# A change to a kernel

A Trainium2 kernel in raw Bass. Each change is traced through the code before it is run; then its result is given, and at the end why.

## The inputs

The reference program's inputs, by name, type and shape:

~~~text
x: float32 [64, 32, 512]
ctx_768: float32 [64, 257, 384]
L0_xattn_Wq: float32 [512, 1024]
L0_xattn_Wk: float32 [384, 1024]
L0_xattn_Wv: float32 [384, 1024]
L0_xattn_Wo: float32 [1024, 512]
L0_xattn_bo: float32 [512]
L0_attn_Wq: float32 [512, 1024]
L0_attn_Wk: float32 [512, 1024]
L0_attn_Wv: float32 [512, 1024]
L0_attn_Wo: float32 [1024, 512]
L0_attn_rel_bias_emb: float32 [32, 16]
L0_ffn_clip_x: float32 [1]
L0_ffn_clip_down: float32 [1]
L0_ffn_w_gate: float32 [1408, 512]
L0_ffn_w_up: float32 [1408, 512]
L0_ffn_w_down: float32 [512, 1408]
~~~

## The kernel

This version passes the check below. Parts that the changes do not touch are left out, as marked.

~~~python
from contextlib import ExitStack
import concourse.bass as bass
import numpy as np
from concourse import mybir
ALU = mybir.AluOpType
ACT = mybir.ActivationFunctionType
F32 = mybir.dt.float32
F32R = mybir.dt.float32r
BF16 = mybir.dt.bfloat16
I32 = mybir.dt.int32
AX_X = mybir.AxisListType.X
P = 128
EPS = 1e-5
# ... lines 14 to 86 left out
def self_units(group_chunks):
# ... lines 88 to 90 left out
    for s in range(4):
        for j in range(8):
            if j:
                u.append((("Q", s, j), ("q0", "q1")[j % 2]))
            if j:
                u += [(("SC", s, j - 1, par), ("s0", "s1")[par]) for par in range(2)]
            u.append((("K", s, j), ("o0", "o1")[j % 2]))
            if j in CHUNK_AT and CHUNK_AT.index(j) < group_chunks[s]:
                u += [(("GUT", chunk), "t1")] if chunk < 11 else [(("DT", chunk - 11, 0), "t1"), (("DT", chunk - 11, 1), "t0")]
                chunk += 1
        u.append((("V2", s, 0, 0), "q0"))
        u += [(("SC", s, 7, par), ("s0", "s1")[par]) for par in range(2)]
        u += [(("V2", s, 0, 1), "q1"), (("V2", s, 1, 0), "q0"), (("V2", s, 1, 1), "q1")]
        for i in range(4):
            u += [(("A2", s, i, b), ("s0", "s1", "o0", "o1")[b]) for b in range(4)]
            if i == 0:
                u.append((("V2", s, 2, 0), "q0"))
            if i == 1:
# ... lines 109 to 120 stand in the diff
    return [(("XQ", 0), "q0"), (("XQ", 1), "q1")]
def gate_up_units(last=False):
    u = [((w, i), (("s0", "s1", "t0"), ("o0", "o1", "t1"))[w == "U"][i % 3]) for i in range(11) for w in "GU"]
    return u + (x_units() if not last else [])
def down_units():
    u = []
    for n in range(4):
        u += [(("DN", n, m), (("q0", "q1", "t0", "t1"), ("s0", "s1", "o0", "o1"))[n % 2][m]) for m in range(4)]
    u.append((("DN", 3, 4), "q0"))
# ... lines 130 to 136 left out
def build_kernel(nc, x, ctx_768, Wq, Wk, Wv, Wo, bo, a_Wq, a_Wk, a_Wv, a_Wo, rel_emb, clip_x, clip_down,
                 w_gate, w_up, w_down, out):
    NB, SQ, D = x.shape
    SK, DC = ctx_768.shape[1:]
    INNER = Wq.shape[1]
    HEADS, DH = 16, 64
    assert INNER == HEADS * DH and SQ == 32 and SK == 2 * P + 1
    TOK = NB * SQ
    TILES = TOK // P
    KD, KC, KI = D // P, DC // P, INNER // P
# ... lines 147 to 156 left out
    x1_dram = out_rows
    ctx = ExitStack()
    with ctx:
        def sem(name):
            return ctx.enter_context(nc.semaphore(name))
# ... lines 162 to 170 left out
        zero, minus_half = constants[:, 0:1], constants[:, 4:8]
# ... lines 172 to 175 left out
        X_BUFS = sb.where["x_two"]
        x_out4 = nc.alloc_sbuf_tensor_at("x_out4", [P, 4, D], F32, offset=X_BUFS)
        group_stats = sb("group_stats", [P, 4, 6], F32)
        group_ln = sb("group_ln", [P, 6, 4], F32)
        tiny = sb("tiny", [P, 16], F32)
        clips = sb("clips", [P, 2], F32)
        xmax = sb("xmax", [P, TILES], F32)
        PHASES = sb.at
        GROUP = 4
        GROUPS = TILES // GROUP
# ... lines 186 to 238 left out
        w2_raw, w2_low, w2_high = {}, {}, {}
# ... lines 240 to 257 left out
        w_stage = nc.alloc_sbuf_tensor_at("w_stage", [P, 2, D], F32, offset=spare.at)
        wd_stage = spare("wd_stage", [P, HID], F32)
        w_nat = nc.alloc_sbuf_tensor_at("w_nat", [P, 2, D], BF16, offset=spare.at)
        wd_nat = spare("wd_nat", [P, HID], BF16)
        w_turned = spare("w_turned", [P, FC, P], BF16)
        aT2 = sb("aT2", [P, 2, KI, P], F32R)
        assert spare.at <= sb.at
        bias = sb("bias", [P, HEADS, SQ], F32)
        x_res2 = sb("x_res2", [P, D], F32)
        assert sb.at == CT0_AT
        xnT2 = sb("xnT2", [P, 2, KD, GROUP, P], F32R)
        mx2 = sb("mx2", [P, GROUP, HEADS], F32)
        sum2 = sb("sum2", [P, HEADS], F32)
        wrow = sb("wrow", [P, 8], F32)
        out_stats = sb("out_stats", [P, GROUP, 6], F32)
        out_ln = sb("out_ln", [P, 6, GROUP], F32)
# ... lines 274 to 279 stand in the diff
        wd_dram = nc.dram_tensor("down_turned", [KD, P, HID], BF16, kind="Internal").ap()
        wgu_dram = nc.dram_tensor("gate_up_turned", [FC, P, 2 * KD * P], BF16, kind="Internal").ap()
        x2_all = nc.alloc_sbuf_tensor_at("x2_all", [P, TILES, D], F32, offset=PHASES)
        sb = Places(nc, PHASES)
        xn3_all = sb("xn3_all", [P, TILES, D], F32)
# ... lines 285 to 289 left out
        row = sb("row", [P, D], F32)
# ... lines 291 to 295 left out
        x_stage = spare("x_stage", [P, 4, D], F32)
# ... lines 297 to 312 left out
        s_xres = sem("x_res_loaded")
# ... lines 314 to 331 left out
        s_x3 = sem("x_normed_for_ffn")
# ... lines 333 to 368 left out
        s_rden = sem("inverse_sum_ready")
        s_scaled = sem("probs_scaled_by_act")
        s_normed = sem("probs_scaled_by_dve")
        s_ln2 = sem("output_norm_step")
        s_wgu = sem("gate_up_chunk_stored")
# ... lines 374 to 379 stand in the diff
            out = {b: 0 for b in BANKS}
            for units, times in lists:
                for b, n in numbered(units)[1].items():
                    out[b] += n * times
            return out
        class Stage:
            def __init__(self, start, sections):
                self.sections, self.end = {}, dict(start)
                for name, units, t0, turns in sections:
                    places, per = numbered(units)[0], total((units, 1))
                    at = {b: self.end[b] - per[b] * t0 for b in BANKS}
# ... lines 391 to 590 left out
        def pe_cross_tile(pe, t, section):
            begun, more = section != "first", section != "last"
# ... lines 593 to 633 left out
        def act_high(act, place, out, in_):
            ps, _ = full(act, place)
            nc.scalar.activation(out, in_(ps), ACT.Copy).then_inc(copied[place[0]], 1)
# ... lines 637 to 648 left out
        def act_group_qk(act, s, j):
            wait_slot(act, s, j)
            for c in range(KC):
                ps, free = full(act, project(("QK", s, j, c, 0)))
                nc.scalar.activation(staged[:, j % 4, :, 0, c * P:(c + 1) * P], tokens_of(ps), ACT.Copy).then_inc(free, 1)
# ... lines 654 to 657 left out
        def act_start_weights(act, r):
# ... lines 659 to 661 left out
            if r:
                ps, free = full(act, project(("RT",)))
                nc.scalar.activation(flat(rem_all[:]), ps[:, 0:KC * NB], ACT.Copy).then_inc(free, 1)
        def act_qk_high(act, t, rg):
            act.wait_ge(s_qraw, 16 * t + 16)
            nc.scalar.activation(qk[:, 0, rg, :, :, :].rearrange("p c b (h q) -> p h (c b) q", h=4),
                                 raw[:, :, rg, :].rearrange("p h (a q) -> p h a q", q=SQ), ACT.Copy).then_inc(s_qhi, 1)
# ... lines 669 to 718 left out
        def act_cross_tile(act, t, section):
            begun, more = section != "first", section != "last"
# ... lines 721 to 786 left out
        def dve_low(dve, place, split, out, high, in_):
            bk, _ = place
            dve.wait_ge(copied[bk], split[1] + 1)
            nc.vector.tensor_tensor(out, in_(bank[bk]), high.bitcast(F32), ALU.subtract).then_inc(drained[bk], 1)
        def project_low(dve, unit, out, high, in_):
            dve_low(dve, project(unit), SPLIT1(unit, 0, "project"), out, high, in_)
        class Chain:
            def __init__(self, dve, done, counter=s_dve):
                self.dve, self.done, self.n, self.counter = dve, done, 0, counter
            def step(self, ins):
                ins.then_inc(self.counter, 1)
                self.n += 1
            def link(self, ins):
                self.step(ins)
                self.dve.wait_ge(self.counter, self.done + self.n)
# ... lines 802 to 816 left out
        def pool_first_self_norm(pool):
            G = nc.gpsimd
            mean, var = (first_self[:, 0:2 * GROUP].rearrange("p (t a) -> p t a", a=2)[:, :, k] for k in range(2))
            wide, root = (first_self[:, k * GROUP:(k + 1) * GROUP] for k in (2, 3))
            pool.wait_ge(s_lnp, steps_before(GROUPS) + FIRST_SELF_STEPS)
            G.tensor_scalar(wide, var, EPS, None, ALU.add).then_inc(s_root, 1)
            pool.wait_ge(s_root, 1)
            G.tensor_tensor(root, wide, minus_half, ALU.pow).then_inc(s_root, 1)
            pool.wait_ge(s_root, 2)
            for i in range(GROUP):
                G.tensor_scalar(x_in2[:, i, :], x_in2[:, i, :], mean[:, i:i + 1], root[:, i:i + 1], ALU.subtract,
                                ALU.mult).then_inc(s_xp, 1)
# ... lines 829 to 837 left out
        def rsqrt_of(ch, stats, ln, tiles):
# ... lines 839 to 841 left out
            mean, spread, var, half, r, y = (ln[:, i, tiles] for i in range(6))
# ... lines 843 to 859 left out
        def dve_group_norm(dve, s, x, out):
            for i in range(GROUP):
                nc.vector.tensor_scalar(out[:, i, :], x[:, i, :], group_ln[:, 0, i:i + 1], group_ln[:, 4, i:i + 1],
                                        ALU.subtract, ALU.mult).then_inc(s_xp, 1)
# ... lines 864 to 867 left out
        def dve_group_q(dve, s, j):
            bk, _ = project(("Q", s, j))
            dve.wait_ge(copied[bk], SPLIT1(("Q", s, j), 0, "project")[1] + 1)
            nc.vector.scalar_tensor_tensor(flat(qT[:, 1, j, :, :]), bank[bk][:], QSCALE, flat(qT[:, 0, j, :, :]).bitcast(F32),
                                           ALU.mult, ALU.subtract).then_inc(drained[bk], 1)
        def dve_group_qk(dve, s, j):
            wait_slot(dve, s, j)
            for c in range(KC):
                ps, free = full(dve, project(("QK", s, j, c, 1)))
                nc.vector.tensor_copy(staged[:, j % 4, :, 1, c * P:(c + 1) * P], tokens_of(ps)).then_inc(free, 1)
        def dve_wq_low(dve, h):
            part = WQ_PARTS[h]
            dve.wait_ge(s_wqhi, h + 1)
            nc.vector.tensor_tensor(wq[:, 1, :, part], wq_raw[:, :, part], wq[:, 0, :, part].bitcast(F32),
                                    ALU.subtract).then_inc(s_wqlo, 1)
# ... lines 883 to 886 left out
        def dve_qk_low(dve, t, rg, section=None):
# ... lines 888 to 891 left out
            nc.vector.tensor_tensor(part[1], raw[:, :, rg, :].rearrange("p h (a q) -> p h a q", q=SQ), part[0].bitcast(F32),
                                    ALU.subtract).then_inc(s_qlo, 1)
# ... lines 894 to 934 left out
        def dve_wo_low(dve, k):
            dve.wait_ge(s_wohi, k + 1)
            nc.vector.tensor_tensor(wo_quarter(wo_low, k), wo_quarter(wo_raw, k), wo_quarter(wo_high, k).bitcast(F32),
                                    ALU.subtract).then_inc(s_wolo, 1)
# ... lines 939 to 945 left out
        def dve_attended(dve, t, b, m, section):
            if m == 0:
                dve.wait_ge(s_last, 4 * t + b)
            ps, free = full(dve, U1(("PV", b, m), t, section))
            nc.vector.tensor_scalar(oT[:, m, :, (b - 1) % 4, :], ps[:].rearrange("p (s q) -> p s q", q=SQ),
                                    c_last[:, (b - 1) % 2, m:m + 1], None, ALU.add).then_inc(free, 1)
        def dve_x_out(dve, t, section):
            ps, free = full(dve, U1(("WO",), t, section))
            dve.wait_ge(s_xb, t)
            dve.wait_ge(s_out, 16 * t)
            nc.vector.tensor_tensor(x_out[:], ps[:], x_res[:], ALU.add).then_inc(free, 1)
        def dve_cross_tile(dve, t, section):
            begun, more = section != "first", section != "last"
            def row_max(b, rg):
                ps, _ = full(dve, U1(("S", b, rg), t, section))
                nc.vector.tensor_reduce(nmax[:, rg:rg + 1], ps[:, 0:SK], AX_X, ALU.max, negate=True).then_inc(s_max, 1)
# ... lines 962 to 964 left out
            def norm(b, rg):
                dve.wait_ge(s_rden, 16 * t + (4 * b + rg + 1))
                nc.vector.tensor_scalar(probs[b % 2][:, rg, 0:2 * P], probs[b % 2][:, rg, 0:2 * P], rden[:, rg:rg + 1], None,
                                        ALU.mult).then_inc(s_normed, 1)
# ... lines 969 to 1051 left out
        def pool_less_last(pool, t, b):
# ... lines 1053 to 1055 left out
            nc.gpsimd.tensor_tensor(c_raw[i][:], c_raw[i][:], row_, ALU.subtract).then_inc(s_sub, 1)
        def pool_split(pool, t, b, section):
# ... lines 1058 to 1067 left out
            G = nc.gpsimd
            G.tensor_tensor(flat(c_nat[i][:, 0, :, :]), flat(c_raw[i][:]), zero.to_broadcast([P, 2 * DC]),
                            ALU.add).then_inc(s_chi, 1)
            pool.wait_ge(s_chi, 4 * t + (b + 1))
            G.tensor_tensor(c_nat[i][:, 1, :, :], c_raw[i][:], c_nat[i][:, 0, :, :].bitcast(F32),
                            ALU.subtract).then_inc(s_nat, 1)
        def pool_bias(pool, t):
            pool.wait_ge(s_wvo, 32)
            pool.wait_ge(s_xres, 16 * t)
            nc.gpsimd.tensor_tensor(x_res[:], x_res[:], bo_all[:], ALU.add).then_inc(s_xb, 1)
        def pool_qk_low(pool, t, rg):
            pool.wait_ge(s_qhi, 4 * t + (rg + 1))
            part = [qk[:, i, rg, :, :, :].rearrange("p c b (h q) -> p h (c b) q", h=4) for i in range(2)]
            nc.gpsimd.tensor_tensor(part[1], raw[:, :, rg, :].rearrange("p h (a q) -> p h a q", q=SQ),
                                    part[0].bitcast(F32), ALU.subtract).then_inc(s_qlo, 1)
# ... lines 1083 to 1103 left out
        def load_ctx(sp, batch, ahead):
# ... lines 1105 to 1107 left out
            last = keys[:, 2 * P:SK, :].rearrange("a k d -> (a k) d").to_broadcast([P, DC])
            sp.dma_start(last_row[ahead % 2][:], last).then_inc(s_ctx[ahead % 2], 16)
# ... lines 1110 to 1115 left out
        def sp_project_all(sp):
# ... lines 1117 to 1165 left out
            sp.dma_start(bo_all[:], bo.rearrange("(a n) -> a n", a=1).to_broadcast([P, D])).then_inc(s_wvo, 16)
            sp.dma_start(x_res[:], rows(x_rows, 0)).then_inc(s_xres, 16)
# ... lines 1168 to 1170 left out
        def sp_cross_tile(sp, t, section):
            more = section != "last"
# ... lines 1173 to 1189 left out
            sp.dma_start(x_res[:], rows(x_rows, t)).then_inc(s_xres, 16)
# ... lines 1191 to 1203 left out
        def own(unit):
            return U2(unit, 0, "self")
# ... lines 1206 to 1243 left out
        def pe_self_v(pe, s, i, n):
            if (s, i, n) == (0, 0, 0):
                pe.wait_ge(s_wlow, 6)
            ps, done = empty(pe, own(("V2", s, i, n)))
            w = (w2_high["v"], w2_low["v"])
            for k in range(KD):
                for part, moving in PARTS:
                    m = pe.matmul(ps[:], xnT2[:, part, k, i, :], w[moving][:, k, 512 * n:512 * (n + 1)],
                                  start=(k, part, moving) == (0, 0, 0), stop=(k, part) == (KD - 1, 1))
            m.then_inc(done, 1)
        def pe_self_attended(pe, s, i):
            pe.wait_ge(s_pd, GROUP * s + i + 1)
            for n in range(2):
                taken(pe, own(("V2", s, i, n)))
            places = [empty(pe, own(("A2", s, i, b))) for b in range(4)]
            for head in range(HEADS):
                d, j = slice(64 * (head % 2), 64 * (head % 2) + 64), head // 2
                for b in range(4):
                    r = slice(SQ * b, SQ * b + SQ)
                    m = pe.matmul(places[b][0][d, j * SQ:(j + 1) * SQ], v2[i % 2][r, head * DH:(head + 1) * DH],
# ... lines 1264 to 1281 stand in the diff
                for part, chunks in enumerate((range(8), range(8, FC))):
                    ps, done = empty(pe, own(("DT", c - FC, part)))
                    for k in chunks:
                        m = pe.transpose(bf16_blocks(ps, 2 * D)[:, k % 8, :], wd_nat[:, k * P:(k + 1) * P], ident16[:])
                    m.then_inc(done, 1)
                return
            ps, done = empty(pe, own(("GUT", c)))
            for w in range(2):
                for k in range(KD):
                    m = pe.transpose(bf16_blocks(ps, 2 * D)[:, KD * w + k, :], w_nat[:, w, k * P:(k + 1) * P], ident16[:])
# ... lines 1292 to 1296 left out
        def pe_self_all(pe):
            pe.wait_ge(s_id16, 1)
            pe.wait_ge(s_emb, 16 * (KPB + 1))
            ps, done = empty(pe, own(("BIAS",)))
            for k in range(SQ // KPB):
# ... lines 1302 to 1304 left out
            for s in range(GROUPS):
# ... lines 1306 to 1309 left out
                    pe_self_k(pe, s, j)
                    if chunk_at(s, j) is not None:
                        pe_turn_weights(pe, chunk_at(s, j))
                pe_self_v(pe, s, 0, 0)
                pe_self_scores(pe, s, 7)
# ... lines 1315 to 1331 stand in the diff
        def act_self_x(act, s):
            for i in range(GROUP):
                act_high(act, own(("XT", s, i)), xnT2[:, 0, :, i, :], lambda ps: ps[:].rearrange("p (k n) -> p k n", k=KD))
        def act_self_q(act, s, j):
            act_copy(act, own(("Q", s, j)), flat(q2[j % 2][:]))
        def act_self_k(act, s, j):
            act_copy(act, own(("K", s, j)), flat(k2[j % 2][:]))
        def act_self_v(act, s, i, n):
            act_copy(act, own(("V2", s, i, n)), v2[i % 2][:, 512 * n:512 * (n + 1)])
        def head_pairs(ps):
# ... lines 1342 to 1348 stand in the diff
        def act_round_weights(act, c):
            if c > FC:
                for part in range(2):
                    full(act, own(("DT", c - FC - 1, part)))
            elif c:
                full(act, own(("GUT", c - 1)))
# ... lines 1355 to 1367 left out
        def act_self_all(act):
            ps, free = full(act, own(("BIAS",)))
            nc.scalar.activation(bias[:].rearrange("p h k -> p k h"), ps[:].rearrange("p (k h) -> p k h", h=HEADS),
                                 ACT.Copy).then_inc(free, 1)
            for s in range(GROUPS):
# ... lines 1373 to 1382 left out
                act_self_v(act, s, 0, 0)
                act_self_v(act, s, 0, 1)
                act_exp(act, s, 0)
                act.wait_ge(s_wgu, 16 * sum(CHUNKS[:s + 1]))
                act_self_v(act, s, 1, 0)
                act_exp(act, s, 1)
                act_self_v(act, s, 1, 1)
                act_self_attended(act, s, 0)
                act_exp(act, s, 2)
                act_self_v(act, s, 2, 0)
                act_self_v(act, s, 2, 1)
# ... lines 1394 to 1403 stand in the diff
        def own_low(dve, unit, out, high, in_):
            dve_low(dve, own(unit), SPLIT2(unit, 0, "self"), out, high, in_)
        def dve_self_x(dve, s, tiles=range(GROUP)):
            for i in tiles:
                own_low(dve, ("XT", s, i), xnT2[:, 1, :, i, :], xnT2[:, 0, :, i, :],
                        lambda ps: ps[:].rearrange("p (k n) -> p k n", k=KD))
        def dve_self_scores(dve, s, j):
            if (s, j) == (0, 0):
                taken(dve, own(("BIAS",)))
            for par in range(2):
                head = 2 * j + par
                ps, free = full(dve, own(("SC", s, j, par)))
                nc.vector.tensor_tensor(pr2[:, :, head, :], ps[:, 0:GROUP * SQ].rearrange("p (t k) -> p t k", k=SQ),
                                        bias[:, head:head + 1, :].to_broadcast([P, GROUP, SQ]), ALU.add).then_inc(free, 1)
        def dve_self_max(dve, s, i, ch):
            V = nc.vector
            if i == 0:
                for par in range(2):
                    taken(dve, own(("SC", s, 7, par)))
            ch.link(V.tensor_reduce(mx2[:, i, :], pr2[:, i, :, :], AX_X, ALU.max))
            V.tensor_tensor(pr2[:, i, :, :], pr2[:, i, :, :],
                            mx2[:, i, :].rearrange("p (h a) -> p h a", a=1).to_broadcast([P, HEADS, SQ]),
                            ALU.subtract).then_inc(s_shift, 1)
        def dve_self_probs(dve, s, i, ch):
            V = nc.vector
            dve.wait_ge(s_exp, GROUP * s + i + 1)
            ch.link(V.tensor_reduce(sum2[:], pr2[:, i, :, :], AX_X, ALU.add))
            ch.link(V.reciprocal(sum2[:], sum2[:]))
            ch.link(V.tensor_tensor(pr2[:, i, :, :], pr2[:, i, :, :],
                                    sum2[:].rearrange("p (h a) -> p h a", a=1).to_broadcast([P, HEADS, SQ]), ALU.mult))
            if s or i > 1:
                for b in range(4):
                    full(dve, own(("A2",) + ((s, i - 2) if i > 1 else (s - 1, i + 2)) + (b,)))
            V.transpose(pT2[i % 2][:], pr2[:, i, :, :]).then_inc(s_pd, 1)
# ... lines 1438 to 1454 stand in the diff
            dve.wait_ge(s_ln2, ch2.n)
            rsqrt_of(ch2, out_stats, out_ln, tiles)
        def dve_short_rsqrt(dve, i, ch2):
            V = nc.vector
            mean, y, r, negative = (out_ln[:, k, i:i + 1] for k in (0, 5, 4, 3))
            dve.wait_ge(s_ln2, ch2.n)
            ch2.link(V.bn_aggr(last_stats[:, 0:2], out_stats[:, i, :]))
            ch2.step(V.tensor_scalar(mean, last_stats[:, 0:1], 1.0, None, ALU.mult))
            ch2.link(V.tensor_scalar(y, last_stats[:, 1:2], EPS, None, ALU.add))
            ch2.step(V.tensor_scalar(negative, y, -0.5, None, ALU.mult))
            ch2.link(V.tensor_scalar(r.bitcast(I32), y.bitcast(I32), -0.5, float(RSQRT_SEED), ALU.mult, ALU.add))
            for _ in range(3):
                ch2.link(V.scalar_tensor_tensor(y, r, negative, r, ALU.mult, ALU.mult))
                ch2.link(V.scalar_tensor_tensor(r, y, 1.5, r, ALU.add, ALU.mult))
        def dve_out_norm(dve, s, tiles, ch2):
            V = nc.vector
            last = s == GROUPS - 1
            for i in range(tiles.start, tiles.stop):
                t = GROUP * s + i
                dst = xn3_all[:, t, :] if last else x_out4[:, i, :]
                if not last:
                    dve.wait_ge(s_out, 16 * t + 16 * (TILES + 2))
                V.tensor_scalar(dst, x_out4[:, i, :], out_ln[:, 0, i:i + 1], out_ln[:, 4, i:i + 1], ALU.subtract,
                                ALU.mult).then_inc(s_x3, 1)
            for i in range(tiles.start, tiles.stop):
                t = GROUP * s + i
# ... lines 1481 to 1486 stand in the diff
            return V.tensor_scalar(out, data, -128.0, ROUND, ALU.max, ALU.add)
        def clamp_rounded(data):
            return nc.vector.tensor_scalar(data, data, ROUND + 127.0, ROUND - 128.0, ALU.min, ALU.max)
        def dve_gate_up_weights(dve, c, ch):
            V = nc.vector
            if c >= FC:
                n = c - FC
                dve.wait_ge(s_down_raw, 16 * n + 16)
                ch.link(V.tensor_reduce(wrow[:, 0:1], wd_stage[:], AX_X, ALU.max, apply_absolute_value=True))
                ch.link(V.tensor_scalar(wrow[:, 2:3], wrow[:, 0:1], 1.0 / 127.0, None, ALU.mult))
                ch.step(V.tensor_scalar(down_scale[:, n:n + 1], wrow[:, 2:3], 1.0, None, ALU.mult))
# ... lines 1498 to 1501 left out
            ch.link(V.tensor_reduce(wrow[:, 0:2], w_stage[:], AX_X, ALU.max, apply_absolute_value=True))
            ch.link(V.tensor_scalar(wrow[:, 2:4], wrow[:, 0:2], 1.0 / 127.0, None, ALU.mult))
# ... lines 1504 to 1510 left out
        def dve_turned(dve, c):
# ... lines 1512 to 1514 left out
            for part, unit in enumerate(units):
                ps, free = full(dve, own(unit))
                k = FC - 8 if part else 8
                nc.vector.tensor_scalar(w_turned[:, 8 * part:8 * part + k, :], bf16_blocks(ps, 2 * D)[:, 0:k, :], 1.0, None,
                                        ALU.mult).then_inc(free, 1)
        def dve_weight(dve, name):
            for h in range(2):
                raw_, high, low = (halves(a)[h] for a in (w2_raw[name], w2_high[name], w2_low[name]))
                dve.wait_ge(s_whigh, 2 * "qkvo".index(name) + h + 1)
                nc.vector.tensor_tensor(low, raw_, high.bitcast(F32), ALU.subtract).then_inc(s_wlow, 1)
        def dve_self_all(dve):
            ch, ch2 = Chain(dve, 0, s_dve), Chain(dve, 0, s_ln2)
            for s in range(GROUPS):
                more = s < GROUPS - 1
                for j in range(8):
# ... lines 1530 to 1544 left out
                    if j == 7 and more:
# ... lines 1546 to 1553 left out
                dve_self_probs(dve, s, 0, ch)
                dve_self_max(dve, s, 2, ch)
                dve.wait_ge(s_wgu, 16 * sum(CHUNKS[:s + 1]))
                dve_self_attended(dve, s, 0)
                dve_self_probs(dve, s, 1, ch)
                dve_self_max(dve, s, 3, ch)
# ... lines 1560 to 1582 stand in the diff
        def load_chunk(sp, c):
            if c >= FC:
                sp.dma_start(wd_stage[:], rows(w_down, c - FC)).then_inc(s_down_raw, 16)
                return
            for w, src in enumerate((w_gate, w_up)):
                sp.dma_start(w_stage[:, w, :], rows(src, c)).then_inc(s_raw, 16)
        def store_turned(sp, c):
            if c < FC:
                taken(sp, own(("GUT", c)))
                sp.dma_start(wgu_dram[c], w_turned[:, 0:2 * KD, :].rearrange("p k n -> p (k n)")).then_inc(s_wgu, 16)
            else:
                for part in range(2):
                    taken(sp, own(("DT", c - FC, part)))
                sp.dma_start(wd_dram[c - FC], w_turned[:].rearrange("p k n -> p (k n)")).then_inc(s_wgu, 16)
        def sp_self_all(sp):
# ... lines 1598 to 1601 left out
            for s in range(GROUPS):
                more = s < GROUPS - 1
                if more:
                    for i in range(GROUP):
                        full(sp, own(("XT", s, i)))
                    sp.wait_ge(s_out, 16 * (GROUP * (s + 2) + 1))
                    load_x1_group(sp, s + 1)
                sp.dma_start(x_res2[:], rows(x1_dram, GROUP * s)).then_inc(s_xres, 16)
                if s:
                    sp.wait_ge(s_x3, GROUP * s)
                    sp.wait_ge(s_ln2, (GROUP + 18 + GROUP) * s)
                    sp.dma_start(xn3_dram[s - 1], x_out4[:].rearrange("p t d -> p (t d)")).then_inc(s_x3st, 16)
                first = sum(CHUNKS[:s])
                for c in range(first, first + CHUNKS[s]):
                    if c + 1 < first + CHUNKS[s]:
                        sp.wait_ge(s_wround, c + 1)
                        load_chunk(sp, c + 1)
                    store_turned(sp, c)
                for i in range(GROUP):
# ... lines 1621 to 1635 stand in the diff
        def on_scalar(n, p):
            return n >= 2 and p >= 3
        def tokens(half):
            return slice(2 * half, 2 * half + 2)
        def pe_x(pe, half, n, section, turn):
            pe.wait_ge(s_xround, 2 * turn + (half + 1))
            ps, done = empty(pe, U3(("XQ", half), n, section))
            for k in range(KD):
                for t in range(2):
                    m = pe.transpose(bf16_blocks(ps, 2 * D)[:, 2 * k + t, :], xq_nat[:, 2 * half + t, k * P:(k + 1) * P],
                                     ident16[:])
            m.then_inc(done, 1)
        def pe_gate_up(pe, n, section):
            for b in ("q0", "q1"):
# ... lines 1650 to 1695 left out
        def act_x_scale(act, half, turn):
# ... lines 1697 to 1699 left out
            nc.scalar.activation(x_stage[:, tokens(half), :], later[:, bass.ds(4 * turn, 2), :], ACT.Copy,
                                 scale=tiny[:, 7:8], bias=ROUND).then_inc(s_xscaled, 1)
# ... lines 1702 to 1705 left out
        def act_x_take(act, half, n, section, turn):
            ps, free = full(act, U3(("XQ", half), n, section))
# ... lines 1708 to 1711 left out
            nc.scalar.activation(dst, bf16_blocks(ps, 2 * D).rearrange("p (k t) n -> p k (t n)", t=2),
                                 ACT.Copy).then_inc(free, 1)
        def act_gate_up(act, n, section):
            for i in range(FC):
                empty(act, U3(("U", i), n, section))
                ps, free = full(act, U3(("G", i), n, section))
                nc.scalar.activation(silu[i % 4][:], ps[:], ACT.Silu, scale=gu_scale[:, i:i + 1]).then_inc(free, 1)
# ... lines 1719 to 1725 left out
        def act_ffn(act):
            act.wait_ge(s_clip, 32)
            nc.scalar.activation(tiny[:, 0:2], clips[:], ACT.Exp, scale=-1.0).then_inc(s_sig, 1)
# ... lines 1729 to 1731 left out
            act.wait_ge(s_x3back, 16)
            act.wait_ge(s_step3, INPUT_SCALE_AT)
            late = tokens(1)
            nc.scalar.activation(x_stage[:, late, :], xn3_all[:, late, :], ACT.Copy, scale=tiny[:, 7:8],
                                 bias=ROUND).then_inc(s_x1, 1)
            act.wait_ge(s_x1, 1)
            nc.scalar.activation(xq_nat[:, late, :], x_stage[:, late, :], ACT.Copy, bias=-ROUND).then_inc(s_x1, 1)
            act_x_take(act, 1, 0, "first", 0)
# ... lines 1740 to 1745 stand in the diff
            act.wait_ge(s_step3, HIDDEN_SCALE_AT)
            for n in range(NCH):
                for p, (i0, i1) in enumerate(PIECES):
                    if (n, p) != (0, 0):
                        data = h_all[:, n, i0:i1, :]
                        nc.scalar.activation(data, data, ACT.Copy, scale=tiny[:, 11:12], bias=ROUND).then_inc(s_hscaled, 1)
# ... lines 1752 to 1757 left out
        def rounded_to_bf16(out, data, link):
            V = nc.vector
            link(V.tensor_scalar(out, data, -ROUND, 127.0, ALU.add, ALU.min))
            return V.tensor_scalar(out, out, -128.0, None, ALU.max)
        def dve_first_x(dve, ch):
# ... lines 1763 to 1768 left out
            ps, free = full(dve, U3(("XQ", 0), 0, "first"))
            V.tensor_copy(xqT[:, :, 0:256], bf16_blocks(ps, 2 * D).rearrange("p (k t) n -> p k (t n)", t=2)).then_inc(free, 1)
        def dve_gate_up(dve, n, section):
# ... lines 1772 to 1779 left out
            for i in range(FC):
# ... lines 1781 to 1783 left out
                ps, free = full(dve, U3(("U", i), n, section))
                V.scalar_tensor_tensor(h_of(i), ps[:], gu_scale[:, FC + i:FC + i + 1], silu[i % 4][:], ALU.mult,
                                       ALU.mult).then_inc(free, 1)
# ... lines 1787 to 1796 left out
        def dve_ffn(dve):
            V = nc.vector
            ch = Chain(dve, 0, s_step3)
            V.tensor_reduce(tiny[:, 4:5], xmax[:], AX_X, ALU.max).then_inc(s_amax, 1)
            dve.wait_ge(s_sig, 1)
            ch.link(V.tensor_scalar(tiny[:, 2:4], tiny[:, 0:2], 1.0, None, ALU.add))
            ch.link(V.reciprocal(tiny[:, 2:4], tiny[:, 2:4]))
            dve.wait_ge(s_amax_all, 1)
            ch.link(V.tensor_scalar(tiny[:, 6:7], tiny[:, 5:6], tiny[:, 2:3], 1.0 / 127.0, ALU.mult, ALU.mult))
            ch.link(V.reciprocal(tiny[:, 7:8], tiny[:, 6:7]))
# ... lines 1807 to 1812 stand in the diff
            assert ch.n == BEFORE_LOOP3
            with dve.Fori(0, NCH - 1) as n:
                dve_gate_up(dve, n, "loop")
            dve_gate_up(dve, NCH - 1, "last")
            ch = Chain(dve, BEFORE_LOOP3, s_step3)
            dve.wait_ge(s_hmax, NCH)
            V.tensor_reduce(tiny[:, 8:9], hmax[:].rearrange("p a b -> p (a b)"), AX_X, ALU.max).then_inc(s_amax, 1)
            dve.wait_ge(s_amax_all, 2)
            ch.link(V.tensor_scalar(tiny[:, 10:11], tiny[:, 9:10], tiny[:, 3:4], 1.0 / 127.0, ALU.mult, ALU.mult))
            ch.link(V.reciprocal(tiny[:, 11:12], tiny[:, 10:11]))
# ... lines 1823 to 1834 left out
            def scaled(k, m):
                ps, free = full(dve, U3(("DN", k, m), 0, "down"))
                if k >= 2:
                    dve.wait_ge(s_store[k % 2][m], 16)
                V.tensor_tensor(y_sb[k % 2][m][:], ps[:], row[:], ALU.mult).then_inc(free, 1)
            def summed(k, m):
                y = y_sb[k % 2][m]
                taken(dve, U3(("DN", k, m), 0, "down"))
                V.tensor_tensor(y[:], y[:], x2_all[:, 4 * k + m, :], ALU.add).then_inc(s_o, 1)
# ... lines 1844 to 1867 left out
            for half in range(2):
                part, place = slice(256 * half, 256 * half + 256), U3(("DN", 3, 3 + half), 0, "down")
                ps, free = full(dve, place)
                if half == 0:
                    dve.wait_ge(s_store[1][3], 16)
                V.tensor_tensor(y[:, part], ps[:, 0:256], row[:, part], ALU.mult).then_inc(free, 1)
                taken(dve, place)
                V.tensor_tensor(y[:, part], y[:, part], x2_all[:, TILES - 1, part], ALU.add).then_inc(s_o, 1)
        def pool_ffn(pool):
            G = nc.gpsimd
            pool.wait_ge(s_amax, 1)
            G.partition_all_reduce(tiny[:, 5:6], tiny[:, 4:5], P, bass.bass_isa.ReduceOp.max).then_inc(s_amax_all, 1)
            pool.wait_ge(s_amax, 2)
            G.partition_all_reduce(tiny[:, 9:10], tiny[:, 8:9], P, bass.bass_isa.ReduceOp.max).then_inc(s_amax_all, 1)
        def sp_ffn(sp):
            sp.wait_ge(s_out, 16 + 32 * TILES)
            sp.wait_ge(s_xscaled, 2 * (NCH - 1))
            sp.wait_ge(s_xround, 2)
            sp.dma_start(x2_all[:], x1_dram.rearrange("(t p) d -> p t d", p=P)).then_inc(s_x2, 16)
# ... lines 1887 to 1890 left out
            for half in range(2):
                part = slice(256 * half, 256 * half + 256)
                sp.wait_ge(s_o, TILES + half)
                sp.dma_start(rows(out_rows, TILES - 1)[:, part], y_sb[1][3][:, part]).then_inc(s_store[half][3], 16)
# ... lines 1895 to 1899 left out
        def _(sp):
# ... lines 1901 to 1903 left out
            sp_cross_tile(sp, TILES - 1, "last")
# ... lines 1905 to 1907 left out
            sp_x1(sp, TILES, "tail")
# ... lines 1909 to 1911 left out
        def _(pool):
            G = nc.gpsimd
            G.memset(zero, 0.0).then_inc(s_const, 1)
            G.memset(minus_half, -0.5).then_inc(s_const, 1)
            pool.wait_ge(s_const, 2)
            pool_first_tile(pool)
            with pool.Fori(1, TILES - 1) as t:
                pool_cross_tile(pool, t, "loop")
            pool_cross_tile(pool, TILES - 1, "last")
# ... lines 1921 to 1926 stand in the diff
            for b in BANKS:
                pe.sem_inc(drained[b], 1)
            pe.wait_ge(s_ident, 16)
            pe_project_all(pe)
            pe_cross_tile(pe, 0, "first")
            with pe.Fori(1, TILES - 1) as t:
                pe_cross_tile(pe, t, "loop")
            pe_cross_tile(pe, TILES - 1, "last")
# ... lines 1935 to 1938 left out
        def _(act):
            act_project_all(act)
            act_cross_tile(act, 0, "first")
            with act.Fori(1, TILES - 1) as t:
                act_cross_tile(act, t, "loop")
            act_cross_tile(act, TILES - 1, "last")
# ... lines 1945 to 1954 left out
            dve_cross_tile(dve, TILES - 1, "last")
# ... lines 1956 to 1961 left out
def kernel(**inputs):
# ... lines 1963 to 1968 left out
    for name in _INS:
        a = _np.ascontiguousarray(inputs[name])
        arrays[f"in_{name}_dram"] = a
        args.append(nc.dram_tensor(f"in_{name}_dram", a.shape, _mybir.dt.from_np(a.dtype), kind="ExternalInput").ap())
    shape = inputs['x'].shape
    args.append(nc.dram_tensor("out_0_dram", shape, _mybir.dt.float32, kind="ExternalOutput").ap())
# ... lines 1975 to 1977 left out
~~~

## The check

Each version is built for the chip and then run in the instruction-level simulator with its race detector on. The run must end, and the outputs must be finite and agree with the reference within bounds. A version can fail by a data race, a semaphore race, a deadlock, NaN or inf, wrong values, a read of memory that it has not written, or a refusal by the build. The simulator fills memory that was never written with NaN and refuses most reads of bytes that still belong to an earlier tile.

## Change 1, to the kernel above

~~~diff
--- before.py
+++ after.py
@@ -109,12 +109,14 @@
                 u.append((("V2", s, 3, 0), "q0"))
             if i == 2 and s < 3:
                 u += [(("XT", s + 1, k), ("t1", "q0", "q1", "o0")[k]) for k in range(4)]
+            if i == 2 and s == 3:
+                u.append((("V2", s, 3, 1), "q1"))
             if i == 3 and s < 3:
                 u.append((("Q", s + 1, 0), "q0"))
-            u.append((("WO2", s, i), "t0"))
+            u.append((("WO2", s, i), "t1" if (s, i) == (3, 3) else "t0"))
             if i == 0:
                 u.append((("V2", s, 2, 1), "q1"))
-            if i == 1:
+            if i == 1 and s < 3:
                 u.append((("V2", s, 3, 1), "q1"))
     return u
 def x_units():
@@ -274,6 +276,8 @@
         last_stats = sb("last_stats", [P, 2], F32)
         gu_wscale = sb("gu_wscale", [P, 2, FC], F32)
         down_scale = sb("down_scale", [P, NCH], F32)
+        x_res_last = nc.alloc_sbuf_tensor_at("x_res_last", [P, 2, D], F32, offset=PHASES + GROUP * D * 4)
+        aT2_last = nc.alloc_sbuf_tensor_at("aT2_last", [P, 2, KI, P], F32R, offset=PHASES + 2 * GROUP * D * 4)
         chosen = nc.alloc_sbuf_tensor_at("chosen", [P, SQ // KPB, P], F32, offset=CT1_AT)
         emb = nc.alloc_sbuf_tensor_at("emb", [P, KPB * HEADS], F32, offset=CT1_AT + P * SQ // KPB * 4)
         xn3_dram = nc.dram_tensor("normed_for_ffn", [GROUPS - 1, P, GROUP * D], F32, kind="Internal").ap()
@@ -374,6 +378,9 @@
         s_wguback = sem("gate_up_back")
         s_x3st = sem("normed_for_ffn_stored")
         s_x3back = sem("normed_for_ffn_back")
+        s_xres_last = sem("x_res_of_last_two_tiles_loaded")
+        s_lstat = sem("last_tile_stats")
+        s_lroot = sem("last_tile_root")
         s_wohi = sem("wo_high_ready")
         s_wolo = sem("wo_low_ready")
         def total(*lists):
@@ -1264,18 +1271,21 @@
                                   pT2[i % 2][r, head, :], start=True, stop=True)
                     if head == HEADS - 1:
                         m.then_inc(places[b][1], 1)
-        def pe_self_out(pe, s, i):
+        def attended_of(s, i):
+            return aT2_last if (s, i) == (GROUPS - 1, GROUP - 1) else aT2
+        def pe_self_out(pe, s, i, ks=range(KI)):
             if (s, i) == (0, 0):
                 pe.wait_ge(s_wlow, 8)
             ps, done = empty(pe, own(("WO2", s, i)))
-            w = (w2_high["o"], w2_low["o"])
+            w, a = (w2_high["o"], w2_low["o"]), attended_of(s, i)
             for b in range(4):
                 taken(pe, own(("A2", s, i, b)))
-            for k in range(KI):
+            for k in ks:
                 for part, moving in PARTS:
-                    m = pe.matmul(ps[:], aT2[:, part, k, :], w[moving][:, k, :],
+                    m = pe.matmul(ps[:], a[:, part, k, :], w[moving][:, k, :],
                                   start=(k, part, moving) == (0, 0, 0), stop=(k, part) == (KI - 1, 1))
-            m.then_inc(done, 1)
+            if ks[-1] == KI - 1:
+                m.then_inc(done, 1)
         def pe_turn_weights(pe, c):
             pe.wait_ge(s_wround, c + 1)
             if c >= FC:
@@ -1315,17 +1325,25 @@
                 pe_self_v(pe, s, 0, 1)
                 pe_self_v(pe, s, 1, 0)
                 pe_self_v(pe, s, 1, 1)
-                for i in range(GROUP):
+                last = s == GROUPS - 1
+                for i in range(2 if last else GROUP):
                     pe_self_attended(pe, s, i)
                     if i < 2:
                         pe_self_v(pe, s, i + 2, 0)
-                    if i == 2 and s < GROUPS - 1:
+                    if i == 2:
                         pe_self_x(pe, s + 1)
-                    if i == 3 and s < GROUPS - 1:
+                    if i == 3:
                         pe_self_q(pe, s + 1, 0)
                     pe_self_out(pe, s, i)
-                    if i < 2:
+                    if i == 0 or (i == 1 and not last):
                         pe_self_v(pe, s, i + 2, 1)
+                if last:
+                    pe_self_attended(pe, s, 2)
+                    pe_self_v(pe, s, 3, 1)
+                    pe_self_out(pe, s, 2, range(KI // 2))
+                    pe_self_attended(pe, s, 3)
+                    pe_self_out(pe, s, 2, range(KI // 2, KI))
+                    pe_self_out(pe, s, 3)
         def act_copy(act, place, out):
             ps, free = full(act, place)
             nc.scalar.activation(out, ps[:], ACT.Copy).then_inc(free, 1)
@@ -1342,7 +1360,7 @@
             return ps[:, 0:KI * SQ].rearrange("p (j q) -> p j q", q=SQ)
         def act_self_attended(act, s, i):
             for b in range(4):
-                act_high(act, own(("A2", s, i, b)), aT2[:, 0, :, SQ * b:SQ * b + SQ], head_pairs)
+                act_high(act, own(("A2", s, i, b)), attended_of(s, i)[:, 0, :, SQ * b:SQ * b + SQ], head_pairs)
         def act_exp(act, s, i):
             act.wait_ge(s_shift, GROUP * s + i + 1)
             nc.scalar.activation(pr2[:, i, :, :], pr2[:, i, :, :], ACT.Exp).then_inc(s_exp, 1)
@@ -1394,10 +1412,13 @@
                 act_exp(act, s, 3)
                 act_self_attended(act, s, 1)
                 act_self_v(act, s, 3, 0)
-                act_self_v(act, s, 3, 1)
+                if s < GROUPS - 1:
+                    act_self_v(act, s, 3, 1)
                 act_self_attended(act, s, 2)
                 if s < GROUPS - 1:
                     act_self_x(act, s + 1)
+                else:
+                    act_self_v(act, s, 3, 1)
                 act_self_attended(act, s, 3)
                 if s < GROUPS - 1:
                     act_self_q(act, s + 1, 0)
@@ -1438,17 +1459,23 @@
         def dve_self_attended(dve, s, i):
             for b in range(4):
                 q = slice(SQ * b, SQ * b + SQ)
-                own_low(dve, ("A2", s, i, b), aT2[:, 1, :, q], aT2[:, 0, :, q], head_pairs)
+                a = attended_of(s, i)
+                own_low(dve, ("A2", s, i, b), a[:, 1, :, q], a[:, 0, :, q], head_pairs)
         def dve_self_out(dve, s, i, ch2):
             V = nc.vector
             t = GROUP * s + i
             ps, free = full(dve, own(("WO2", s, i)))
-            dve.wait_ge(s_xres, 16 * t + 16 * (TILES + 1))
+            if t < TILES - 2:
+                dve.wait_ge(s_xres, 16 * t + 16 * (TILES + 1))
+                res = x_res2[:]
+            else:
+                dve.wait_ge(s_xres_last, 16)
+                res = x_res_last[:, t - (TILES - 2), :]
             if t == 0:
                 dve.wait_ge(s_out, 16 * (TILES + 1))
             if s and i == 0:
                 dve.wait_ge(s_x3st, 16 * s)
-            V.tensor_tensor(x_out4[:, i, :], ps[:], x_res2[:], ALU.add).then_inc(free, 1)
+            V.tensor_tensor(x_out4[:, i, :], ps[:], res, ALU.add).then_inc(free, 1)
             taken(dve, own(("WO2", s, i)))
             ch2.step(V.bn_stats(out_stats[:, i, :], x_out4[:, i, :]))
         def dve_out_rsqrt(dve, tiles, ch2):
@@ -1481,6 +1508,29 @@
                 dst = xn3_all[:, t, :] if last else x_out4[:, i, :]
                 dve.wait_ge(s_x3, t + 1)
                 ch2.step(V.tensor_reduce(xmax[:, t:t + 1], dst, AX_X, ALU.max, apply_absolute_value=True))
+        def dve_last_max(dve, ch2):
+            V = nc.vector
+            i, t = GROUP - 1, TILES - 1
+            mean, root, ends = out_ln[:, 0, i:i + 1], out_ln[:, 4, i:i + 1], tiny[:, 12:14]
+            dve.wait_ge(s_ln2, ch2.n)
+            V.bn_aggr(last_stats[:, 0:2], out_stats[:, i, :]).then_inc(s_lstat, 1)
+            ch2.step(V.tensor_reduce(tiny[:, 12:13], x_out4[:, i, :], AX_X, ALU.max))
+            ch2.step(V.tensor_reduce(tiny[:, 13:14], x_out4[:, i, :], AX_X, ALU.min))
+            dve.wait_ge(s_ln2, ch2.n)
+            dve.wait_ge(s_lroot, 2)
+            ch2.link(V.tensor_scalar(ends, ends, last_stats[:, 0:1], root, ALU.subtract, ALU.mult))
+            ch2.link(V.tensor_reduce(xmax[:, t:t + 1], ends, AX_X, ALU.max, apply_absolute_value=True))
+        def dve_last_norm(dve):
+            i, t = GROUP - 1, TILES - 1
+            nc.vector.tensor_scalar(xn3_all[:, t, :], x_out4[:, i, :], last_stats[:, 0:1], out_ln[:, 4, i:i + 1],
+                                    ALU.subtract, ALU.mult).then_inc(s_x3, 1)
+        def pool_last_root(pool):
+            i = GROUP - 1
+            wide, root = out_ln[:, 3, i:i + 1], out_ln[:, 4, i:i + 1]
+            pool.wait_ge(s_lstat, 1)
+            nc.gpsimd.tensor_scalar(wide, last_stats[:, 1:2], EPS, None, ALU.add).then_inc(s_lroot, 1)
+            pool.wait_ge(s_lroot, 1)
+            nc.gpsimd.tensor_tensor(root, wide, minus_half[:, 0:1], ALU.pow).then_inc(s_lroot, 1)
         def clamp(data, inverse, out, link):
             V = nc.vector
             link(V.tensor_scalar(data, data, inverse, 127.0, ALU.mult, ALU.min))
@@ -1560,23 +1610,26 @@
                 dve_self_out(dve, s, 0, ch2)
                 dve_self_attended(dve, s, 1)
                 dve_self_probs(dve, s, 2, ch)
-                dve_self_out(dve, s, 1, ch2)
-                if not more:
+                if more:
+                    dve_self_out(dve, s, 1, ch2)
+                    dve_self_attended(dve, s, 2)
+                    dve_self_x(dve, s + 1)
+                    dve_self_probs(dve, s, 3, ch)
+                    dve_self_out(dve, s, 2, ch2)
+                    dve_self_attended(dve, s, 3)
+                    dve_self_out(dve, s, 3, ch2)
+                else:
+                    dve_self_probs(dve, s, 3, ch)
+                    dve_self_out(dve, s, 1, ch2)
+                    dve_self_attended(dve, s, 2)
                     dve_out_rsqrt(dve, slice(0, 2), ch2)
-                dve_self_attended(dve, s, 2)
-                if more:
-                    dve_self_x(dve, s + 1)
-                dve_self_probs(dve, s, 3, ch)
-                dve_self_out(dve, s, 2, ch2)
-                dve_self_attended(dve, s, 3)
-                if not more:
                     dve_out_norm(dve, s, slice(0, 2), ch2)
+                    dve_self_attended(dve, s, 3)
+                    dve_self_out(dve, s, 2, ch2)
                     dve_short_rsqrt(dve, 2, ch2)
                     dve_out_norm(dve, s, slice(2, 3), ch2)
-                dve_self_out(dve, s, 3, ch2)
-                if not more:
-                    dve_short_rsqrt(dve, 3, ch2)
-                    dve_out_norm(dve, s, slice(3, 4), ch2)
+                    dve_self_out(dve, s, 3, ch2)
+                    dve_last_max(dve, ch2)
             dve.wait_ge(s_ln2, ch2.n)
         def load_x1_group(sp, s):
             sp.dma_start(x_in2[:], x1_dram[s * WIDE:(s + 1) * WIDE, :].rearrange("(t p) d -> p t d", p=P)).then_inc(s_xin, 16)
@@ -1621,15 +1674,18 @@
                     t = GROUP * s + i
                     taken(sp, own(("WO2", s, i)))
                     sp.dma_start(rows(x1_dram, t), x_out4[:, i, :]).then_inc(s_out, 16)
-                    if i < GROUP - 1:
+                    if i < GROUP - 1 and (more or i == 0):
                         sp.dma_start(x_res2[:], rows(x1_dram, t + 1)).then_inc(s_xres, 16)
                     if not more and i == 0:
+                        sp.dma_start(x_res_last[:], x1_dram[(TILES - 2) * P:, :].rearrange("(t p) d -> p t d", p=P)).then_inc(s_xres_last, 16)
                         sp.wait_ge(s_wgu, 16 * (FC + KD))
                         sp.dma_start(wdT[:].rearrange("p c k n -> p c (k n)"), wd_dram.rearrange("c p n -> p c n")).then_inc(s_wguback, 16)
                         sp.dma_start(wguT[:].rearrange("p c w k n -> p c (w k n)"), wgu_dram.rearrange("c p n -> p c n")).then_inc(s_wguback, 16)
                         sp.wait_ge(s_x3st, 16 * (GROUPS - 1))
-                        sp.dma_start(xn3_all[:, 0:GROUP * (GROUPS - 1), :].rearrange("p (s t) d -> p s (t d)", t=GROUP),
-                                     xn3_dram.rearrange("s p n -> p s n")).then_inc(s_x3back, 16)
+                        sp.dma_start(xn3_all[:, 0:GROUP, :].rearrange("p t d -> p (t d)"), xn3_dram[0]).then_inc(s_x3back, 16)
+                    if not more and i == GROUP - 1:
+                        sp.dma_start(xn3_all[:, GROUP:GROUP * (GROUPS - 1), :].rearrange("p (s t) d -> p s (t d)", t=GROUP),
+                                     xn3_dram[1:].rearrange("s p n -> p s n")).then_inc(s_x3back, 16)
                 if more:
                     load_chunk(sp, first + CHUNKS[s])
         PIECES = ((0, 1), (1, 3), (3, 5), (5, 8), (8, FC))
@@ -1740,6 +1796,8 @@
             act_copy(act, U3(("ROW",), 0, "first"), row[:])
             act.wait_ge(s_gu, 1)
             act.wait_ge(s_out, 16 + 32 * TILES)
+            act.wait_ge(s_x3back, 32)
+            act.wait_ge(s_x3, TILES)
             with act.Fori(0, NCH - 1) as n:
                 act_gate_up(act, n, "loop")
             act_gate_up(act, NCH - 1, "last")
@@ -1807,6 +1865,7 @@
             dve.wait_ge(s_x3back, 16)
             assert ch.n == INPUT_SCALE_AT
             dve_first_x(dve, ch)
+            dve_last_norm(dve)
             V.tensor_scalar(gu_scale[:], gu_wscale[:].rearrange("p w c -> p (w c)"), tiny[:, 6:7], None,
                             ALU.mult).then_inc(s_gu, 1)
             dve.wait_ge(s_gu, 1)
@@ -1921,6 +1980,7 @@
             full(pool, U1(("S", 3, 3), TILES - 1, "last"))
             G.memset(emb[:], 0.0).then_inc(s_blocks, 1)
             pool_bias(pool, TILES)
+            pool_last_root(pool)
             pool_ffn(pool)
         @block.tensor
         def _(pe):
~~~

### Trace

1. Hunks in order.
- `self_units`: for s=3, `V2(3,3,1)` (q1) moves behind `A2(3,2)`; `WO2(3,3)` moves from t0 to t1.
- New tensors `x_res_last` at PHASES+GROUP·D·4 and `aT2_last` at PHASES+2·GROUP·D·4; new semaphores `s_xres_last`, `s_lstat`, `s_lroot`.
- `attended_of`; `pe_self_out` takes `ks` and increments only after the last k.
- PE last group: `WO2(3,2)` is split around `A2(3,3)`.
- ACT: `attended_of`, and `act_self_v(3,3,1)` moved.
- DVE: residual of tiles 14 and 15 from `x_res_last`; new `dve_last_max`, `dve_last_norm`, `pool_last_root`; last group reordered.
- SP: two `x_res2` loads dropped, `x_res_last` load added, xn3 reload split in two.
- `act_ffn`: two more waits; `dve_ffn` and Pool call the new functions.

2. Sizes. `WO2` fills one bank with D columns, so D=512, TILES=16, GROUP·D·4=8192. `x_res_last` covers PHASES+8192..+12288; `aT2_last` covers PHASES+16384..+24576 (2·8·128·4 bytes). Both are placed at fixed offsets, so no space grows. `xn3_all` is first at PHASES with 2048 bytes per tile: `x_res_last` aliases tiles 4–5, `aT2_last` tiles 8–11. The phase-2 owners of those bytes are allocated in lines left out; the lines cannot show their last use.

3. Bank order, s=3. The list gives q1: V2(3,0,1), (1,1), (2,1), (3,1); PE and ACT keep that order. t0: WO2 0,1,2; t1: WO2(3,3). s0/s1/o0/o1: A2 0..3 in order. With `range(2)` the branches `i == 2`, `i == 3` are not reached for s=3, so `pe_self_x(pe, 4)` is never called. The later `XQ` units follow through `numbered`. Counts agree.

4. Does `V2(3,3,1)` overwrite `v2[1]` while `A2(3,1)` reads it? ACT's copy waits `full(V2(3,3,1))`, a matmul issued after A2(3,1); the Trainium skill, "PSUM — Partial Sum Buffer", states that matmuls start and complete in program order. Ordered. A2(3,3) waits `taken(V2(3,3,n))` before reading.

5. Split `WO2(3,2)`. First call: k=0..3, `start` at k=0, `ks[-1]`=3, no increment. A2(3,3) then runs in s0,s1,o0,o1, so its start flags clear other banks, not t0. Second call: `empty` and `taken` are waits already met, k=4..7, `stop` at 7, increment. `aT2` stays intact because tile 3 goes to `aT2_last`.

6. Deadlock question. PE A2(3,2) needs `s_pd`≥15 (probs 2). DVE then runs probs(3,3): `s_exp`≥16, given by ACT before attended(1); `full(A2(3,1))`, already issued. out(3,1) needs WO2(3,1), which needs DVE attended(1), earlier. PE out(3,2) needs DVE attended(2), which needs ACT attended(2), which needs only A2(3,2). PE A2(3,3) needs ACT v(3,3,1), `s_pd`≥16 and the drains of attended(2), all earlier. DVE attended(3) then out(3,2): PE has A2(3,3) before the second half. out(3,2) waits `s_xres_last`; SP issues it after `taken(WO2(3,0))`. No cycle.

7. `aT2_last` writers. ACT writes part 0 for b=0..3, all k; DVE writes part 1; PE reads after `taken(A2(3,3,b))`. All 128 columns and, as for `aT2`, both 64-partition halves are written before the read.

8. `s_xres`. Loads remaining for s=3: tile 12 at group top, tile 13 at i=0. DVE waits for t<14 only: t=13 needs 16·13+16·17=480, unchanged. The tile-13 load follows `taken(WO2(3,0))`, so tile 12's read is done.

9. `x_res_last` source. It reads `x1_dram` rows of tiles 14–15. They were stored in phase 1; SP waited `s_out`≥16·(4·4+1)=272 at s=2 before `load_x1_group(sp, 3)`, covering them. Is the later store onto row 14 ordered after this read? SP stores after `taken(WO2(3,2))`; DVE increments that after `wait_ge(s_xres_last, 16)`. Ordered, tile 15 likewise. `s_xres_last` has one DMA. Index t−14 = 0,1 is in range.

10. Reload into tiles 4..11. It is issued after `taken(WO2(3,3))`: DVE's add has read `x_res_last[:,1]`, and `full(WO2(3,3))` means PE finished `aT2_last`. The read of `x_res_last[:,0]` is covered by SP's `taken(WO2(3,2))`. DVE's norm writes tiles 12–15, disjoint. Readers of tiles 4–11 are `act_x_scale` inside the loop, behind `s_x3back`≥32. The loop comes after the new wait, but lines 1719–1725 and 1729–1731 are left out.

11. `s_x3back` now has two DMAs. ACT and DVE still wait `s_x3back`≥16 for tiles 0–3. Can the second DMA's increments meet that wait? DMA 1 is issued at i=0. Between it and DMA 2, SP waits only `taken(WO2(3,1..3))`; `s_x3st` and `s_wgu` are waited before DMA 1. PE, ACT and DVE in the printed phase-2 code never wait on `s_x3back`: the waits at 16 are in `act_ffn` and `dve_ffn`. So nothing orders DMA 1's completion, or the waits at 16, before DMA 2's issue. The Trainium skill, "DMA: Bandwidth & Descriptors", warns that two DMAs in flight on one semaphore let a later DMA's engine completions fill the count, and that completion is not FIFO per issuing engine. The wait at 16 can therefore be met by a mix of the two. In time, DMA 1 sits behind the two large weight reloads and probably lands before DMA 2, yet the waits execute around or after DMA 2's issue: DVE reaches it after `dve_last_max`, `s_sig` and `s_amax_all`, while SP issues DMA 2 straight after `taken(WO2(3,3))`. The wait at 16 is unordered against DMA 2's increment: a semaphore race, with a read of `xn3_all` tiles 0–3 behind it.

12. Last-tile statistics. `bn_aggr` into `last_stats` waits `s_ln2`≥ch2.n, covering bn_stats(3,3) and the linked reads of short_rsqrt(2). Pool waits `s_lstat`, writes `out_ln[:,3,3]`, waits `s_lroot`≥1, writes the root; shapes are [P,1]; `pow` on Pool with SBUF operands matches `pool_first_self_norm`'s form. Earlier DVE uses of column 3 in group 2 are linked before `s_lstat`. DVE waits `s_lroot`≥2. `tiny[:,12:14]` is written by the two reduces before the wait on `s_ln2`. The largest absolute normed value lies at the row's max or min, so `xmax[:,15]` is right. Pool's `pool_ffn` waits `s_amax`, raised after `dve_last_max`; no cycle.

13. `dve_last_norm`. It reads `x_out4[:,3]`, `last_stats` and the root, all waited for earlier on DVE. `s_x3` reaches 15 in phase 2 (12,13,14 in order, waits t+1 consistent) and 16 here; ACT waits `s_x3`≥16 before its loop. It is outside `ch`, so `BEFORE_LOOP3` holds. Does a phase-3 buffer reuse `last_stats`, `out_ln` or `x_out4` before then? Those offsets are in lines left out. The SP wait on `s_ln2` (26·s) concerns s≤3 tops only and is unchanged.

14. Weighing. Bank order, counts and new operands close; no deadlock is found. The printed fault is step 11: `s_x3back`≥16 with a second DMA on the same semaphore and no ordering line. It is structural, though its effect on data depends on timing. The aliasing of steps 2 and 13 rests on unseen lines and ranks lower. The forecast is a semaphore race at the `s_x3back` wait.

Verdict before the run: it fails with a semaphore race (chance of passing: 30 in 100).

### Result

The version failed with a semaphore race.

~~~text
SemaphoreRace: SP (I-715) increments semaphore 213:normed_for_ffn_back from 16 to 32 and is not ordered after Activation (I-9864)'s wait for it >= 16, which can be met by SP (I-708) (incremented it to 16) and also by this update: on hardware the wait may pass after either.
~~~

## Trying a fix

Step 11 found this. Semaphore 213 is `s_x3back`: I-708 is the reload of tiles 0–3, I-715 that of tiles 4–11, and I-9864 the wait at 16 in `act_ffn`. The second reload needs its own count, also for the equal wait in `dve_ffn`.

~~~diff
--- before.py
+++ after.py
@@ -379,4 +379,5 @@
         s_x3st = sem("normed_for_ffn_stored")
         s_x3back = sem("normed_for_ffn_back")
+        s_x3late = sem("later_normed_for_ffn_back")
         s_xres_last = sem("x_res_of_last_two_tiles_loaded")
         s_lstat = sem("last_tile_stats")
@@ -1686,5 +1687,5 @@
                     if not more and i == GROUP - 1:
                         sp.dma_start(xn3_all[:, GROUP:GROUP * (GROUPS - 1), :].rearrange("p (s t) d -> p s (t d)", t=GROUP),
-                                     xn3_dram[1:].rearrange("s p n -> p s n")).then_inc(s_x3back, 16)
+                                     xn3_dram[1:].rearrange("s p n -> p s n")).then_inc(s_x3late, 16)
                 if more:
                     load_chunk(sp, first + CHUNKS[s])
@@ -1797,5 +1798,5 @@
             act.wait_ge(s_gu, 1)
             act.wait_ge(s_out, 16 + 32 * TILES)
-            act.wait_ge(s_x3back, 32)
+            act.wait_ge(s_x3late, 16)
             act.wait_ge(s_x3, TILES)
             with act.Fori(0, NCH - 1) as n:
~~~

Each reload now has one semaphore, so both waits at 16 on `s_x3back` can be met only by tiles 0–3, and ACT enters its loop after tiles 4–11 land. One semaphore more is used; the message's number 213 suggests that 256 is not reached. The main risk is a hidden second fault: `dve_last_norm` reads phase-2 buffers beside phase-3 ones placed in left-out lines. A pass is more likely than not. Chance of passing: 72 in 100.

The patched version passed the check.

The run confirms that with `s_x3late` the race is gone and that no second fault hid behind it in the simulator; the patched version was not run on a chip. The patch cures the fault: each reload has its own count, no order between the two is added, and both reloads keep their places. It gives up one more semaphore. The try says that the second reload needs its own count. That is one cure and not the only one: by the rule below, a wait on SP for `s_x3back` at 16 before the second reload would also order its increment, at the price of holding SP there (not run).

## Why change 1 failed

The rule that decides the case: an increment that a wait does not count but that can meet it must be ordered after that wait, or after the increments that the wait counted. Here it was ordered after neither, since SP's waits between the two reloads, `taken(sp, own(("WO2", s, i)))` for i=1..3, follow neither. The rule is a settled point about waits for at least a count. Before the change one DMA reloaded tiles 0–11, so the count of 16 had one source.

A chip can be harmed (not run). The Trainium skill, "DMA: Bandwidth & Descriptors", says a later DMA's early engine completions can fill a shared count. It also says a strongly ordered increment lands only after earlier writes of its own SDMA engine, so it covers no other engine. Tiles 0–3 could be read stale.

The trace in hindsight. The forecast before the first run was right, and step 11 decided it. Steps 2, 10 and 13 rested on left-out lines: the phase-2 owners of the `x_res_last` and `aT2_last` bytes, the readers of tiles 4 onward, and phase-3 reuse of `last_stats`, `out_ln` and `x_out4`. The patched version keeps all those accesses unchanged and passed, so they raised no fault in the simulator; on the chip, not run. Step 11's "probably lands before DMA 2" was a guess that no chip run shows.

To carry over. When one DMA is split into two on the same semaphore, list every existing wait at 16 and check that the second DMA's increment is ordered after each of them, or after the first DMA's full count; otherwise, for instance, give the second DMA its own semaphore, or raise the wait to the sum of both counts where it can wait for both.
